# A change to a kernel

A Trainium2 kernel in Tile. Each change is traced through the code before it is run; then its result is given, and at the end why.

## The inputs

The reference program's inputs, by name, type and shape:

~~~text
x: float32 [4, 256, 48, 48]
L0_conv_w_qkv: float32 [1536, 256]
L0_conv_w_out: float32 [256, 512]
L0_conv_b_out: float32 [256]
L1_conv_w_h1: float32 [256, 1, 11, 3]
L1_conv_w_v1: float32 [256, 1, 3, 11]
L1_conv_w_h2: float32 [256, 1, 11, 3]
L1_conv_w_v2: float32 [256, 1, 3, 11]
L1_conv_bn_gamma: float32 [256]
L1_conv_bn_beta: float32 [256]
L1_conv_bn_mean: float32 [256]
L1_conv_bn_var: float32 [256]
L2_conv_theta_w: float32 [64, 256]
L2_conv_theta_b: float32 [64]
L2_conv_phi_w: float32 [64, 256]
L2_conv_phi_b: float32 [64]
L2_conv_g_w: float32 [64, 256]
L2_conv_g_b: float32 [64]
L2_conv_W_w: float32 [256, 64]
L2_conv_W_b: float32 [256]
L2_conv_bn_gamma: float32 [256]
L2_conv_bn_beta: float32 [256]
L3_conv_attn_w1: float32 [64, 256]
L3_conv_attn_w2: float32 [256, 64]
L3_conv_refine_w: float32 [256, 1, 3, 3]
L3_conv_refine_b: float32 [256]
~~~

## The kernel

This version passes the check below. Parts that the changes do not touch are left out, as marked.

~~~python
from contextlib import ExitStack
from itertools import chain
import concourse.bass as bass
import concourse.tile as tile
from concourse import mybir
from concourse.masks import make_identity
from concourse._compat import with_exitstack
F32 = mybir.dt.float32
AF = mybir.ActivationFunctionType
ALU = mybir.AluOpType
AX = mybir.AxisListType
P = 128
HW = 48
N = HW * HW
NK = 2
HEADS = 8
D = 64
NPAIR = HEADS // 2
JB = N // P
SL = 384
NSL = N // SL
# ... lines 22 to 25 left out
GN_EPS = 1e-5
BN_EPS = 1e-5
IN_EPS = 1e-5
SLOPE = 0.01
AS = 16
GRID = 13
PAD = 6
V_BOUT, V_G1, V_B1, V_M1, V_V1, V_WB, V_G2, V_B2, V_RB = range(9)
def _taps():
    at = set()
# ... lines 36 to 44 left out
    for _ in gen:
# ... lines 46 to 50 left out
L2C = NSL // 2
HALF = N // 2
LW = 2 * SL // P
SHIFT = {
# ... lines 55 to 61 left out
):
    nc = tc.nc
    B = x.shape[0]
    ctx = ExitStack()
    cpool = ctx.enter_context(tc.tile_pool(name="const", bufs=1))
    xpool = ctx.enter_context(tc.tile_pool(name="x", bufs=1))
    small = ctx.enter_context(tc.tile_pool(name="small", bufs=2))
# ... lines 69 to 72 left out
    def sc_tile():
        return ps_sc.tile([P, 2, 512], F32, tag="sc", name="sc")
    def pj_tile():
        return ps_pj.tile([P, 512], F32, tag="pj", name="pj")
    xv = x.rearrange("b (k p) n -> p k b n", p=P)
    ov = out.rearrange("b (k p) n -> p k b n", p=P)
    NX = B - 1
# ... lines 80 to 83 left out
    def load_x(b):
        parts = 3 if b == 0 else 1
        for i in range(parts):
            cols = slice(i * N // parts, (i + 1) * N // parts)
            for k in range(NK):
                eng = nc.scalar if b == 0 and k else nc.sync
# ... lines 90 to 93 left out
    vec = cpool.tile([P, 9, NK], F32, name="vec")
# ... lines 95 to 109 left out
    w2 = cpool.tile([D, NK * P], F32, name="w2")
# ... lines 111 to 119 left out
    mwy = cpool.tile([P, B, NK, 2], F32, name="mwy")
# ... lines 121 to 144 left out
    bst = cpool.tile([P, NK, B * NSL, 6], F32, name="bst")
    def rsqrt(o, i):
        nc.gpsimd.tensor_tensor(o, i, mhalf[:, : i.shape[1]], ALU.pow)
    GN_TICKS = NSL + 4
    of_k, clock = {}, {"t": -1}
    def gn(b, res, halves=range(NK), slices=range(NSL), first=False, placed=False):
# ... lines 151 to 181 left out
        def inverse():
            ps = columns()
            nc.tensor.matmul(ps[:, 0:NK], lhsT=gmat, rhs=res["sq"], start=True, stop=True)
            gv = small.tile([P, NK], F32, tag="gn_gv", name="gn_gv")
            nc.vector.tensor_scalar(gv, ps[:, 0:NK], GN_EPS, None, ALU.add)
            res["rs_"] = small.tile([P, NK], F32, tag="gn_rs", name="gn_rs", bufs=6)
            rsqrt(res["rs_"], gv)
# ... lines 189 to 229 left out
    rpool = main.enter_context(tc.tile_pool(name="rinv", bufs=1))
    lp = main.enter_context(tc.tile_pool(name="l1", bufs=1))
    HALVES = (slice(0, D), slice(D, P))
    def scores(u, j):
        ps = sc_tile()
# ... lines 235 to 246 left out
    def value(u, j, h):
        v = u["of"]["v"]
# ... lines 249 to 281 left out
    def total(u):
        ab = [pj_tile()[:, :SL] for _ in range(2)]
        for h, c in enumerate(HALVES):
            for r, out in zip(HALVES, ab):
                nc.tensor.matmul(
                    out[c], lhsT=ones[r], rhs=u["acc"][r, h, :], start=True, stop=True
                )
        if "shift" in u["of"]:
            rows = [op.tile([P, SL + 1], F32, tag="o", name="row")[:, :SL] for _ in ab]
        else:
            row = hpool.tile([P, 2, SL], F32, tag="half", name="row")
            rows = [row[:, i, :] for i in range(2)]
        for i in range(2):
            nc.scalar.copy(rows[i], ab[i])
        u["l6"] = small.tile([P, 2, LW], F32, tag="l6", name="l6")
        for c in HALVES:
            for i in range(2):
                nc.sync.dma_start(
                    u["l6"][c, i, :],
                    rows[i][c.start : c.start + 1, :].rearrange("o (p w) -> o p w", w=LW),
                )
# ... lines 303 to 320 left out
    def take(u):
        u["raw"] = rpool.tile([P, 2, SL], F32, tag="raw", name="raw")
        nc.scalar.copy(u["raw"], u["av"][:, :, :SL])
    def fold(u, eng):
        u["sum"] = u["o"]()
        eng.tensor_add(u["sum"], u["raw"][:, 0, :], u["raw"][:, 1, :])
    def divide(u, eng):
        o = u["sum"]
        eng.tensor_mul(o, o, u["rinv"])
        if "shift" in u["of"]:
            eng.tensor_scalar(o, o, u["of"]["shift"], None, ALU.add)
    def total_here(u):
        ps = pj_tile()
        for h, c in enumerate(HALVES):
# ... lines 335 to 337 left out
        u["l"] = ps
    def note(u):
        two = small.tile([P, 2], F32, tag="two", name="two")
        nc.vector.tensor_reduce(two[:, 0:1], u["l"][:, :SL], AX.X, ALU.add)
# ... lines 342 to 348 stand in the diff
        for _, fn in taps_due[:n]:
            fn()
        del taps_due[:n]
    FREE = 10**6
    EVICTED = (1, 2, 3, 4)
    AT_TOTAL, AT_FOLD, AT_INVERT, AT_DIVIDE, AT_AFTER = 3, 2, 5, 9, 11
    def last(u, t):
        take(u)
# ... lines 357 to 364 stand in the diff
                (fills, AT_TOTAL, lambda: total(u)), (due, AT_FOLD, lambda: fold(u, nc.gpsimd)),
                (due, AT_INVERT, lambda: invert(u)),
                (due, AT_DIVIDE, lambda: divide(u, nc.gpsimd)),
            ]
            after = AT_AFTER
        todo += [(fills, after, fn) for fn in u["after"]]
        for when, dt, fn in todo:
            when.setdefault(t + dt, []).append(fn)
    def attend(phases):
        groups = []
        for units, work, others in phases:
            for slot, fns in work.items():
                fills.setdefault(len(groups) + slot, []).extend(fns)
            st = {"others": [[gen, n, a, z, 0, 0] for gen, n, a, z in others], "at": 0}
            groups += [(u, g, st) for u in units for g in range(NG)]
        prev = None
        def lanes(some, st, t, ends):
            for lane in some:
                gen, n, a, z, done, ready = lane
                until = -(-n * (st["at"] + 1 - a) // (z - a))
                clock["final"] = final = st["at"] == z - 1
                while final or (done < until and t >= ready and not ends):
                    wait = next(gen, None)
                    if wait is None:
# ... lines 389 to 391 left out
        def do(table, t, which=lambda rank: True):
            jobs = [job if isinstance(job, tuple) else (5, job) for job in table.pop(t, ())]
            table[t] = [job for job in jobs if not which(job[0])]
            for rank, fn in sorted((job for job in jobs if which(job[0])), key=lambda job: job[0]):
                fn()
                if rank in EVICTED:
                    take_taps(1)
        for t, (u, g, st) in enumerate(groups):
            for j in range(g * G, (g + 1) * G):
                scores(u, j)
            do(fills, t, lambda rank: rank < 1)
            if prev is not None:
                add_up(*prev)
            do(due, t)
            ends = prev is not None and prev[1] == NG - 1
# ... lines 407 to 410 left out
            do(fills, t)
# ... lines 412 to 414 left out
            if prev is not None:
# ... lines 416 to 426 left out
        last(pu, len(groups))
        for t in sorted(set(due) | set(fills)):
            do(fills, t)
            do(due, t)
    wqv = wqkv.rearrange("(k p) (t c) -> p k t c", p=P, t=3)
    def project(b, norm, pair):
# ... lines 433 to 435 left out
        at = {}
# ... lines 437 to 445 left out
        def norms():
            w = at["w"]
            ps = pj_tile()
# ... lines 449 to 455 left out
            for k in range(NK):
                nc.scalar.activation(
                    w[:, k], w[:, k], AF.Identity, scale=norm["rs"][:, k : k + 1]
# ... lines 459 to 471 left out
        def qk(s, t):
            cols = slice(s * SL, (s + 1) * SL)
            to = pair["qk"[t]][:, cols]
# ... lines 475 to 521 left out
        def scale():
            n2 = small.tile([P, 2], F32, tag="n2", name="n2")
            nc.vector.tensor_reduce(n2, at["ss"], AX.X, ALU.add)
            nc.vector.tensor_scalar(n2, n2, 1e-24, None, ALU.max)
            rn = small.tile([P, 2], F32, tag="rn", name="rn")
            rsqrt(rn, n2)
            at["rn"] = rn
# ... lines 529 to 576 left out
            "scale": 1.0, "of": pair, "o": o_tile,
# ... lines 578 to 630 left out
    TURNS, ROUND, ROUND_TURNS = (2, 2, 3, 5, 6, 8), -1, (2, 4, 6, 8)
    def paced(gen):
        at, count, wait, turns = -9, 0, 0, TURNS
        while True:
            t, slot = clock["t"], clock["slot"]
            count = count if t == at else 0
# ... lines 637 to 639 left out
            if not clock["final"] and (t < at + wait or count >= most):
# ... lines 641 to 643 left out
            if wait is None:
                return
            at, count = t, count + 1
# ... lines 647 to 704 left out
    def strips(b, k, norm, res):
# ... lines 706 to 724 left out
        for n, taps in enumerate(ROUNDS):
# ... lines 726 to 729 left out
            to = bufs[(n + 1) % 3][:, :, 0]
            if last:
                res["acc"] = lp.tile([P, AS, AS], F32, tag="l1acc", name="l1acc")
                to = res["acc"].rearrange("p r c -> p (r c)")
# ... lines 734 to 739 left out
    def strips_pe(b, k, norm, res):
# ... lines 741 to 747 left out
        parts = wo.rearrange("p c n -> p (c n)").rearrange(
# ... lines 749 to 806 left out
    def gated(b, k, norm, res):
        acc = res["acc"]
        gate = lp.tile([P, AS, AS], F32, tag="gate", name="gate")
# ... lines 810 to 813 left out
        nc.scalar.activation(gate, acc, AF.Exp, bias=nb1[:, k : k + 1], scale=-1.0)
        yield 1
        nc.vector.tensor_scalar(gate, gate, 1.0, None, ALU.add)
        nc.vector.reciprocal(gate, gate)
        nc.vector.tensor_scalar(acc, gate, norm["nb"][:, k : k + 1], None, ALU.mult)
        nc.vector.tensor_scalar(
            gate, gate, norm["rs"][:, k : k + 1], 1.0, ALU.mult, ALU.add
# ... lines 821 to 823 left out
        up = gate.unsqueeze(3).to_broadcast([P, AS, AS, 3])
# ... lines 825 to 831 left out
    def project2(b, norm, s2):
        at = {}
        def start():
# ... lines 835 to 838 left out
            ps = pj_tile()
# ... lines 840 to 853 left out
            w = wqp.tile([P, NK, 3, P], F32, tag="w", name="w2")
            w = w.rearrange("p k t o -> p k (t o)")[:, :, : 3 * D]
            w = w.rearrange("p k (t d) -> p k t d", d=D)
            for k in range(NK):
                nc.scalar.activation(
                    w[:, k], w2c[:, k], AF.Identity, scale=norm["rs"][:, k : k + 1]
# ... lines 860 to 870 left out
        def both(s):
            ps = pj_tile()[:, :SL]
# ... lines 873 to 883 left out
            c = s % L2C
            nc.scalar.activation(
                s2["q"][HALVES[s // L2C], c * SL : (c + 1) * SL], ps[theta], AF.Identity,
                bias=at["bias"][theta, 0:1],
            )
        def g(s):
            ps = pj_tile()
# ... lines 891 to 898 left out
            nc.scalar.copy(
# ... lines 900 to 903 left out
                fetch(s + 2)
        return start, [[(1, lambda s=s: both(s)), (2, lambda s=s: g(s))] for s in range(NSL)]
    Y = {}
    def y_of(b):
# ... lines 908 to 915 stand in the diff
                nc.tensor.matmul(
                    out[cc], lhsT=Ww[r, c0 : c0 + D],
                    rhs=y_of(b)[r, c * SL : (c + 1) * SL], start=True, stop=True,
                )
        return [(c, ab[0]), (c + L2C, ab[1])]
# ... lines 921 to 931 stand in the diff
    def tap_matrices():
        xs = xsp.tile([P, NK, SL + 1], F32, tag="xs", name="taps3")
        xs = xs.rearrange("p k s -> p (k s)")[:, : NK * 3 * 4 * 32]
        made["taps3"] = taps3 = xs.rearrange("p (k d j o) -> p k d j o", k=NK, d=3, j=4)
        nc.gpsimd.memset(xs, 0.0)
        yield 1
        for (j, q), dc in SHIFT.items():
            r = slice(32 * q, 32 * q + 32)
            for k in range(NK):
                w = rfw[r, j, k, :].rearrange("p (d c) -> p d c", c=3)[:, :, dc : dc + 1]
                nc.gpsimd.tensor_tensor(
                    taps3[r, k, :, j, :],
                    ident[r, 32 * q : 32 * q + 32].unsqueeze(1).to_broadcast([32, 3, 32]),
                    w.to_broadcast([32, 3, 32]), ALU.mult,
                )
            yield 1
    def sample_means(b):
        for k in range(NK):
            nc.vector.bn_aggr(
                mwy[:, b, k, :],
                bst[:, k, b * NSL : (b + 1) * NSL, :].rearrange("p s f -> p (s f)"),
            )
    norms0 = [{} for _ in range(B)]
    norms1 = [{} for _ in range(B)]
    norms2 = [{"mv": mx[:, b]} for b in range(B)]
    pairs = [[{"p": p} for p in range(NPAIR)] for _ in range(B)]
    twos = [{} for _ in range(B)]
    def l1_all(b):
# ... lines 960 to 963 left out
        for _ in range(NSL - 1):
# ... lines 965 to 967 left out
        for _ in range(6):
# ... lines 969 to 973 left out
        for k in range(NK):
# ... lines 975 to 983 left out
            if k == 0:
                for s in range(NSL):
                    nc.vector.bn_stats(norm2["st"][:, k, s, :], X[b][:, k, s * SL : (s + 1) * SL])
# ... lines 987 to 989 left out
    def l1_last(b, ahead):
        norm, norm2 = norms1[b], norms2[b]
        res = [{} for _ in range(NK)]
# ... lines 993 to 996 left out
        def stats(k):
            for s in range(NSL):
                nc.vector.bn_stats(norm2["st"][:, k, s, :], X[b][:, k, s * SL : (s + 1) * SL])
# ... lines 1000 to 1021 left out
    l1 = [paced(l1_all(b)) for b in range(NX)]
    ahead = gn(B - 1, norms1[B - 1])
    lanes = l1_last(B - 1, ahead)
    def part(gen, n, last):
        while n > 0 or last:
            wait = next(gen, None)
            if wait is None:
# ... lines 1029 to 1034 left out
    def follow(start, slices, norm):
# ... lines 1036 to 1040 left out
        for c in range(L2C):
            while clock["t"] in taken:
                yield 1
            for _, fn in slices[c] + slices[c + L2C]:
                fn()
            yield 1
    def spread(work, fns, slots):
        for i, fn in enumerate(fns):
            work.setdefault(slots[i * len(slots) // len(fns)], []).append(fn)
# ... lines 1050 to 1052 left out
    def receive(s):
        cols = slice(s * SL, (s + 1) * SL)
        nc.sync.dma_start(X[NX][:, :, cols], xv[:, :, NX, cols])
# ... lines 1056 to 1062 left out
    for i, (b, p) in enumerate(order):
        work, others = {}, []
        if i + 1 < len(order):
            new = projs[i + 1]
            work[0] = [new["start"]]
            for s in range(NCH):
                work[NG * s + AT_CHUNK] = new["chunk"](s)
            for slot, fn in zip((n - 5, n - 3, n - 2, n - 1), new["scale"]):
                work[slot] = [fn]
            if i + 2 < len(order):
                work[n // 2] = [projs[i + 2]["prefetch"]]
                work[NG * (NCH - 1) + AT_CHUNK].append(projs[i + 2]["norms"])
        else:
            start, slices = project2(0, norms2[0], twos[0])
            work[1] = [start]
            for s in range(NSL):
                work[NG * s + AT_CHUNK] = slices[s]
        if (b, p) == (2, 0):
            for s in range(NSL):
                work.setdefault(s, []).append(lambda s=s: send(s))
                work.setdefault(s + NG, []).append(lambda s=s: receive(s))
        if (b, p) == (0, 0):
            for c in range(1, NX):
                work.setdefault(10 * c, []).append(lambda c=c: load_x(c))
            others.append((tap_weights(), WEIGHT_TICKS, 2, n - 2))
        if b > 0:
            end = n - 2 if p == NPAIR - 1 else n + 1
            others.append((l1[b - 1], FREE, 2 if p == 0 else 0, end))
        if (b, p) == (B - 1, NPAIR - 1):
            others.append((part(ahead, L1_AHEAD, False), L1_AHEAD, n - L1_AHEAD - 3, n))
        if p == 1 and b + 1 < B:
            others.append((gn(b + 1, norms0[b + 1], placed=True), NSL + 1, 0, n - 3 * NG))
        phases.append(([l0_unit(b, p, c, pairs[b][p]) for c in range(NCH)], work, others))
    n = L2C * NG
    for b in range(B):
        work, others = {}, []
        def stats(b, c):
            return [lambda k=k: w_stats(b, k, c) for k in range(NK)]
        if b > 0:
            spread(work, stats(b - 1, 1), [4, 5])
            spread(work, stats(b - 1, 2), [13, 14])
        if b + 1 < B:
            spread(work, stats(b, 0), [22, 23])
            start, slices = project2(b + 1, norms2[b + 1], twos[b + 1])
            if b + 2 < B:
                work[AT_TOTAL] = [(6, start)]
                for c in range(L2C):
                    work[NG * c + AT_PLACE] = slices[c] + slices[c + L2C]
            for gen in lanes:
                others.append((pace(gen), 1000, 4 if b == 0 else 0, n + 1))
            at = [s for s in range(n) if s in work or s % NG == AT_TOTAL]
            taken.update(b * n + len(order) * NCH * NG + s for s in at)
            if b + 2 == B:
                others.append((follow(start, slices, norms2[b + 1]), 1000, 0, n))
# ... lines 1117 to 1122 stand in the diff
    _drain(gn(0, norms0[0], first=True))
    projs[0]["norms"]()
    projs[0]["start"]()
    projs[1]["prefetch"]()
# ... lines 1127 to 1129 left out
        projs[0]["squares"](s)
    for fn in projs[0]["scale"]:
        fn()
    for s in range(NCH):
# ... lines 1134 to 1143 stand in the diff
    strict.enter_context(
        tc.manual_schedule(
            engines={
                mybir.EngineType.PE, mybir.EngineType.DVE, mybir.EngineType.Activation,
# ... lines 1148 to 1153 left out
    lp = l3.enter_context(tc.tile_pool(name="l3", bufs=1))
# ... lines 1155 to 1159 left out
    def cv_tile():
        return ps_cv.tile([P, 2, 512], F32, tag="cv", name="cv")
# ... lines 1162 to 1169 left out
    CH = (HB + 2) * W2
    CL = CH - 2
    pads = [lp.tile([P, W2 * W2], F32, tag=f"pad{i}", name=f"pad{i}") for i in range(4)]
    shifted = [lp.tile([P, 4, CH], F32, tag=f"sh{i}", name=f"sh{i}") for i in range(3)]
# ... lines 1174 to 1178 left out
    def w_product(i, c, ps):
        n, k = TILES[i]
        for j, cc in enumerate(HALVES):
            for h, r in enumerate(HALVES):
                c0 = k * P + j * D
                nc.tensor.matmul(
                    ps[cc, h, :SL], lhsT=Ww[r, c0 : c0 + D],
# ... lines 1186 to 1206 stand in the diff
    means = lp.tile([P, B, NK], F32, name="means")
    for k in range(NK):
        nc.vector.scalar_tensor_tensor(
            means[:, :, k], mwy[:, :, k, 0], sc2[:, k : k + 1], mx[:, :, k, 0], ALU.mult, ALU.add
        )
    all_b = bi2.unsqueeze(1).to_broadcast([P, B, NK])
# ... lines 1213 to 1219 stand in the diff
    gm = lp.tile([P, B, NK], F32, name="gm")
    edge = lp.tile([P, B, NK], F32, name="edge")
    minus = lp.tile([P, B, NK], F32, name="minus")
    dev = lp.tile([P, B, NK], F32, name="dev")
    dev2 = lp.tile([P, B, NK], F32, name="dev2")
    def edges():
        nc.vector.tensor_copy(gm.rearrange("p b k -> p (b k)"), of_groups)
        nc.vector.tensor_sub(edge, gm, all_b)
    def centres():
# ... lines 1229 to 1239 stand in the diff
            )
    def border(i):
        n, k = TILES[i]
        v = rows_of(i)
# ... lines 1244 to 1251 left out
    def square(i, c):
        n, k = TILES[i]
        if n not in squares3:
            squares3[n] = small.tile([P, NK, L2C], F32, tag="ssq", name="ssq")
        junk = lp.tile([P, GW], mybir.dt.bfloat16, tag="junk", name="junk3")
        nc.scalar.activation(
            junk.rearrange("p (h r c) -> p h r c", h=2, c=HW), inside(i, c), AF.Square,
# ... lines 1259 to 1323 stand in the diff
                self.rsa = small.tile([P, NK], F32, tag="rsa", name="rsa")
                nc.vector.tensor_mul(self.rsa, of["rs"], ga)
# ... lines 1326 to 1333 stand in the diff
            self.i, (n, self.k) = i, TILES[i]
            self.b = SEQ[n]
            self.chain = chains[n]
            self.z = XT[self.b][:, self.k, :]
            self.ps = {}
        def products(self, s):
            g, h = s // 2, s // L2C
            if s % 2 == 0:
                self.ps[g] = cv_tile()
            now["ps"] = self.ps[g][:, s % 2, SL:]
            out = self.ps[g][:, s % 2, :SL].rearrange("p (r c) -> p r c", c=HW)
            sh = shifted[(2 * self.i + h) % 3].rearrange("p j (r c) -> p j r c", c=W2)
            r0 = (s % L2C) * RS
            for dr in range(3):
                for j in range(4):
                    held = slice(0, HELD[j])
                    nc.tensor.matmul(
                        out[32 * j : 32 * j + 32], lhsT=made["taps3"][held, self.k, dr, j, :],
                        rhs=sh[held, j, r0 + dr : r0 + dr + RS, 0:HW],
# ... lines 1353 to 1363 left out
        def centre(self):
            self.c = small.tile([P, 1], F32, tag="in_c", name="in_c", bufs=3)
            nc.vector.tensor_scalar(self.c, self.st[:, 0, 0:1], -1.0 / GW, None, ALU.mult)
# ... lines 1367 to 1372 left out
        def moments(self):
            self.mv = mv = small.tile([P, 2], F32, tag="in_mv", name="in_mv")
            nc.vector.tensor_reduce(mv, self.st, AX.X, ALU.add)
            nc.vector.tensor_scalar(mv, mv, 1.0 / N, None, ALU.mult)
# ... lines 1377 to 1379 left out
            nc.vector.scalar_tensor_tensor(ve, d, -1.0, d, ALU.mult, ALU.mult)
            nc.vector.tensor_add(mv[:, 1:2], mv[:, 1:2], ve)
        def stats(self, s):
            if s == 0:
                self.bn = small.tile([P, NSL, 6], F32, tag="in_bn", name="in_bn")
            nc.vector.bn_stats(self.bn[:, s, :], self.ps[s // 2][:, s % 2, :SL])
        def aggregate(self):
            self.mv = small.tile([P, 2], F32, tag="in_mv", name="in_mv")
            nc.vector.bn_aggr(self.mv, self.bn.rearrange("p s f -> p (s f)"))
        def scales(self):
            k, ch = self.k, self.chain
            ve = small.tile([P, 1], F32, tag="in_ve2", name="in_ve2")
            nc.vector.tensor_scalar(
                ve, self.mv[:, 1:2], ch.rsa2[:, k : k + 1], IN_EPS, ALU.mult, ALU.add
            )
            self.ri = small.tile([P, 1], F32, tag="in_ri", name="in_ri")
            rsqrt(self.ri, ve)
            my = small.tile([P, 1], F32, tag="in_my", name="in_my")
            rb = vec[:, V_RB, k : k + 1]
            nc.vector.scalar_tensor_tensor(
                my, self.mv[:, 0:1], ch.rsa[:, k : k + 1], rb, ALU.mult, ALU.add
# ... lines 1401 to 1403 left out
        def shift(self):
            k = self.k
            self.sc = small.tile([P, 1], F32, tag="in_sc", name="in_sc")
            nc.vector.tensor_mul(self.sc, self.chain.rsa[:, k : k + 1], self.ri)
            self.sf = small.tile([P, 1], F32, tag="in_sf", name="in_sf")
            nc.vector.tensor_mul(self.sf, self.off, self.ri)
        def scale(self, g, fr=None):
            z = self.cols(g)
            if fr is not None:
                z = z.rearrange("p (h s) -> p h s", h=2)
            nc.scalar.activation(
                z, z if fr is None else fr[:, :, :SL], AF.Identity, bias=self.sf, scale=self.sc
            )
        def leak(self, g):
            z = self.cols(g)
            nc.vector.scalar_tensor_tensor(z, z, SLOPE, z, ALU.mult, ALU.max)
        def gain(self, g):
            z = self.cols(g).rearrange("p (r c) -> p r c", c=HW)
            r0 = 1 + 2 * RS * g
            nc.vector.scalar_tensor_tensor(
                z, rows_of(self.i)[:, r0 : r0 + 2 * RS, 1 : 1 + HW],
                bi2[:, self.k : self.k + 1], z, ALU.add, ALU.add,
            )
        def store(self, g, eng=None):
            (eng or nc.sync).dma_start(
                ov[:, self.k, self.b, g * GW : (g + 1) * GW], self.cols(g)
            )
# ... lines 1431 to 1457 stand in the diff
    for c in range(L2C):
        grow(1, c, ahead[c])
        if c + 1 < L2C:
# ... lines 1461 to 1476 stand in the diff
            held[c] = w_product(i, c, w_tile())
        for c in range(L2C):
            at(t - 9 + c, PRODUCT, lambda c=c: product(c))
            at(t - 9 + c, GROW, lambda c=c: grow(i, c, held[c]))
            at(t - 8 + c, SQUARE, lambda c=c: square(i, c))
        at(t - 9, PLACE, lambda: border(i))
    def put_tile(t, cv, final):
        for s in range(NSL):
            at(t + s, CONV, lambda s=s: cv.products(s))
        if final:
            for s in range(NSL - 1):
                at(t + s + 1, MOMENTS, lambda s=s: cv.stats(s))
            return
        for g in range(NG3):
            at(t + 2 * g + 2, EVICT, lambda g=g: cv.evict(g))
            at(t + 2 * g + 3, SQUARE, lambda g=g: cv.square(g))
        at(t + 3, FRONT, cv.centre)
# ... lines 1494 to 1506 stand in the diff
        if i > 1:
            put_before(t, i)
        if i:
# ... lines 1510 to 1520 stand in the diff
        if t == T - 1:
            cv = convs[-1]
            cv.stats(NSL - 1)
            cv.aggregate()
            cv.scales()
            cv.shift()
            for g in range(NG3):
                cv.scale(g, cv.ps[g])
                cv.leak(g)
                cv.gain(g)
                cv.store(g)
    said = nc.values_load(sound[0:1, 0:1])
# ... lines 1533 to 1555 left out
):
    nc = tc.nc
    B = x.shape[0]
    cpool = ctx.enter_context(tc.tile_pool(name="g_const", bufs=1))
    xpool = ctx.enter_context(tc.tile_pool(name="g_x", bufs=1))
    small = ctx.enter_context(tc.tile_pool(name="g_small", bufs=2))
# ... lines 1562 to 1564 left out
    def sc_tile():
        return ps_sc.tile([P, 2, 512], F32, tag="sc", name="sc")
    def pj_tile():
        return ps_pj.tile([P, 512], F32, tag="pj", name="pj")
# ... lines 1569 to 1575 left out
    vec = cpool.tile([P, 9, NK], F32, name="vec")
    nc.scalar.dma_start(vec, vecs)
    dw = cpool.tile([P, 4, NK, 33], F32, name="dw")
    nc.scalar.dma_start(dw, dww)
    thphi = cpool.tile([P, NK, P], F32, name="thphi")
    nc.scalar.dma_start(thphi, thphi_w.rearrange("(k p) o -> p k o", p=P))
    thphib = cpool.tile([D, 2], F32, name="thphib")
    nc.scalar.dma_start(thphib, thphi_b)
    gw = cpool.tile([P, NK, D], F32, name="gw")
    nc.scalar.dma_start(gw, g_w.rearrange("(k p) o -> p k o", p=P))
    gb = cpool.tile([P, D], F32, name="gb")
    nc.scalar.dma_start(gb, g_b.to_broadcast([P, D]))
    Ww = cpool.tile([P, NK * P], F32, name="Ww")
    for r in (0, D):
        nc.scalar.dma_start(Ww[r : r + D, :], W_w)
    w1 = cpool.tile([P, NK, D], F32, name="w1")
    nc.scalar.dma_start(w1, attn_w1.rearrange("(k p) o -> p k o", p=P))
    w2 = cpool.tile([D, NK * P], F32, name="w2")
    nc.scalar.dma_start(w2, attn_w2)
    rfw = cpool.tile([P, NK, 9], F32, name="rfw")
    nc.scalar.dma_start(rfw, refine_w)
    ident = cpool.tile([P, P], F32, name="ident")
    make_identity(nc, ident)
    gmat = cpool.tile([P, P], F32, name="gmat")
    nc.gpsimd.memset(gmat, 0.125)
    nc.gpsimd.affine_select(
        out=gmat, in_=gmat, compare_op=ALU.is_ge, fill=0.0, base=0,
        pattern=[[-8, 16], [0, 8]], channel_multiplier=1,
    )
    nc.gpsimd.affine_select(
        out=gmat, in_=gmat, compare_op=ALU.is_ge, fill=0.0, base=7,
        pattern=[[8, 16], [0, 8]], channel_multiplier=-1,
    )
    mhalf = cpool.tile([P, NK], F32, name="mhalf")
    nc.gpsimd.memset(mhalf, -0.5)
    def rsqrt(o, i):
        nc.gpsimd.tensor_tensor(o, i, mhalf[:, : i.shape[1]], ALU.pow)
    GN_TICKS = 8
    def gn(b, res):
# ... lines 1615 to 1624 left out
        ps = pj_tile()
# ... lines 1626 to 1634 left out
        ps = pj_tile()
        nc.tensor.matmul(ps[:, 0:NK], lhsT=gmat, rhs=sq, start=True, stop=True)
        gv = small.tile([P, NK], F32, tag="gn_gv", name="gn_gv")
# ... lines 1638 to 1681 left out
    def attend(units, pools):
# ... lines 1683 to 1703 left out
        def divide(u):
            r = u["odd"] * D
            s = D - r
            rinv = rpool.tile([P, 2, SL], F32, tag="rinv", name="rinv")
            nc.vector.reciprocal(rinv[r : r + D], u["av"][s : s + D, :, :SL])
            nc.vector.tensor_mul(
                u["o"].rearrange("p (h s) -> p h s", h=2), u["av"][r : r + D, :, :SL],
                rinv[r : r + D],
            )
        _drain(units[0]["prep"](units[0])[0])
        scores(units[0], 0)
        for i, u in enumerate(units):
            after = units[i + 1] if i + 1 < len(units) else None
            fills = list(u["fill"]())
# ... lines 1718 to 1720 left out
            total = sum(n for _, n in fills)
# ... lines 1722 to 1734 left out
    with ExitStack() as l0:
# ... lines 1736 to 1816 left out
        def l0_unit(b, pair, norm, h, c):
            cols = slice(c * IC, (c + 1) * IC)
            u = {"odd": h, "v0": h * D, "pt": {}}
            def prep(u):
                first = h == 0 and c == 0
# ... lines 1822 to 1866 left out
        for i, u in enumerate(units):
            def fill(i=i):
                if i and units[i - 1]["at"][2] == 1:
                    b, pair, _, c = units[i - 1]["at"]
# ... lines 1871 to 1877 left out
        b, pair, _, c = units[-1]["at"]
        _drain(out_proj(b, pair, c))
    ypool = ctx.enter_context(tc.tile_pool(name="g_y", bufs=1))
    y = ypool.tile([P, (B + 1) // 2, N], F32, name="y")
    bst = ypool.tile([P, NK, B * NSL, 6], F32, name="bst")
    with ExitStack() as l12:
        lp = l12.enter_context(tc.tile_pool(name="g_l1", bufs=1))
# ... lines 1885 to 1914 left out
        def layer1(b, k, norm):
# ... lines 1916 to 1967 left out
            gate = lp.tile([P, AS, AS], F32, tag="gate", name="gate")
# ... lines 1969 to 2031 left out
        def w_mul(b, k, s):
            r = (b % 2) * D
            ps = pj_tile()
            nc.tensor.matmul(
                ps[:, :SL], lhsT=Ww[r : r + D, k * P : (k + 1) * P],
                rhs=y_of(b)[:, s * SL : (s + 1) * SL], start=True, stop=True,
            )
            return ps
        def w_stats(b):
            for k in range(NK):
                for s in range(NSL):
                    ps = w_mul(b, k, s)
                    nc.vector.bn_stats(bst[:, k, b * NSL + s, :], ps[:, :SL])
                    yield
# ... lines 2046 to 2082 left out
        _drain(w_stats(B - 1))
    with ExitStack() as l3:
        lp = l3.enter_context(tc.tile_pool(name="g_l3", bufs=1))
        wk = l3.enter_context(tc.tile_pool(name="g_l3w", bufs=2))
        mv2 = lp.tile([P, NK, 2], F32, name="mv2")
        for k in range(NK):
            nc.vector.bn_aggr(mv2[:, k, :], bst[:, k].rearrange("p s f -> p (s f)"))
        sc2 = lp.tile([P, NK], F32, name="sc2")
        var2 = lp.tile([P, NK], F32, name="var2")
# ... lines 2092 to 2094 left out
        bi2 = lp.tile([P, NK], F32, name="bi2")
# ... lines 2096 to 2114 left out
        def before_conv(b):
# ... lines 2116 to 2136 left out
            hl = small.tile([D, 2], F32, tag="hl", name="hl")
# ... lines 2138 to 2206 left out
def kernel_body(tc, *args):
    sound = usual_path(tc, *args)
# ... lines 2209 to 2269 left out
~~~

## The check

Each version is built for the chip and then run in the instruction-level simulator with its race detector on. The run must end, and the outputs must be finite and agree with the reference within bounds. A version can fail by a data race, a semaphore race, a deadlock, NaN or inf, wrong values, a read of memory that it has not written, or a refusal by the build. The simulator fills memory that was never written with NaN and refuses most reads of bytes that still belong to an earlier tile. Tile gives a tile its slot at its first write; tiles of one tag take their slots in the order in which the code first writes them, while other ready work may be reordered; a deadlock over slots is found when the kernel is built.

## Change 1, to the kernel above

~~~diff
--- before.py
+++ after.py
@@ -342,7 +342,7 @@
         nc.vector.tensor_reduce(two[:, 1:2], u["l"][:, :SL], AX.X, ALU.min)
         nc.vector.tensor_add(lsum[:, 0:1], lsum[:, 0:1], two[:, 0:1])
         nc.vector.tensor_tensor(lmin[:, 0:1], lmin[:, 0:1], two[:, 1:2], ALU.min)
-    due, fills = {}, {}
+    due, fills, noted = {}, {}, []
     taps_due = []
     QUOTA = (1, 1, 0, 2, 2, 1, 2, 1, 2)
     def take_taps(n):
@@ -357,8 +357,12 @@
         if u.get("soon"):
             todo = [
                 (fills, 1, lambda: total_here(u)), (due, 2, lambda: fold(u, nc.vector)),
-                (due, 2, lambda: divide(u, nc.vector)), (due, 2, lambda: note(u)),
+                (due, 2, lambda: divide(u, nc.vector)),
             ]
+            if u.get("final"):
+                noted.append(lambda: note(u))
+            else:
+                todo.append((due, 2, lambda: note(u)))
             after = 3
         else:
             todo = [
@@ -908,8 +912,12 @@
         if b // 2 not in Y:
             Y[b // 2] = bigv.tile([P, 2, HALF], F32, tag="v", name="y")
         return Y[b // 2][:, b % 2, :]
-    def w_mul(b, k, c):
-        ab = [pj_tile()[:, :SL] for _ in range(2)]
+    def w_mul(b, k, c, wide=False):
+        if wide:
+            both = sc_tile()
+            ab = [both[:, i, :SL] for i in range(2)]
+        else:
+            ab = [pj_tile()[:, :SL] for _ in range(2)]
         for i, cc in enumerate(HALVES):
             for r, out in zip(HALVES, ab):
                 c0 = k * P + i * D
@@ -921,11 +929,19 @@
     def w_stats(b, k, c):
         for s, ps in w_mul(b, k, c):
             nc.vector.bn_stats(bst[:, k, b * NSL + s, :], ps)
+    mv3 = cpool.tile([P, NK, 2], F32, name="mv3")
+    var3 = cpool.tile([P, NK], F32, name="var3")
+    def earlier(k):
+        n = (B - 1) * NSL
+        nc.vector.bn_aggr(mv3[:, k, :], bst[:, k, :n].rearrange("p s f -> p (s f)"))
+        nc.vector.tensor_scalar(
+            var3[:, k : k + 1], mv3[:, k, 1:2], (B - 1) / B, BN_EPS, ALU.mult, ALU.add
+        )
     def l2_unit(b, c, s2):
         return {
             "pt": {}, "qc": slice(c * SL, (c + 1) * SL), "of": s2, "after": [],
             "paired": PAIRED if b == B - 1 else range(NG), "scale": D ** -0.5,
-            "soon": b == B - 1,
+            "soon": b == B - 1, "final": b == B - 1 and c == L2C - 1,
             "o": lambda: y_of(b)[:, c * SL : (c + 1) * SL],
         }
     made = {}
@@ -1117,6 +1133,8 @@
         else:
             spread(work, stats(b, 0), [16, 17])
             spread(work, stats(b, 1), [23, 24])
+            spread(work, [lambda n=n: sample_means(n) for n in range(NX)], [7, 10, 15])
+            spread(work, [lambda k=k: earlier(k) for k in range(NK)], [18, 21])
             others.append((tap_matrices(), 1 + len(SHIFT), 4, 22))
         phases.append(([l2_unit(b, c, twos[b]) for c in range(L2C)], work, others))
     projs[0]["prefetch"]()
@@ -1134,10 +1152,30 @@
         projs[0]["values"](s)
     projs[1]["norms"]()
     attend(phases)
-    for b in range(NX):
-        sample_means(b)
+    last_y = [w_mul(B - 1, k, L2C - 1, wide=True) for k in range(NK)]
     for k in range(NK):
-        w_stats(B - 1, k, L2C - 1)
+        for s, ps in last_y[k]:
+            nc.vector.bn_stats(bst[:, k, (B - 1) * NSL + s, :], ps)
+    sample_means(B - 1)
+    sc2 = cpool.tile([P, NK], F32, name="sc2")
+    bi2 = cpool.tile([P, NK], F32, name="bi2")
+    step = cpool.tile([P, NK], F32, name="step")
+    var2 = cpool.tile([P, NK], F32, name="var2")
+    nc.vector.tensor_sub(step, mwy[:, B - 1, :, 0], mv3[:, :, 0])
+    nc.vector.tensor_mul(var2, step, step)
+    nc.vector.scalar_tensor_tensor(
+        var3, mwy[:, B - 1, :, 1], 1.0 / B, var3, ALU.mult, ALU.add
+    )
+    nc.vector.scalar_tensor_tensor(
+        var2, var2, (B - 1) / B / B, var3, ALU.mult, ALU.add
+    )
+    rsqrt(sc2, var2)
+    nc.vector.scalar_tensor_tensor(
+        bi2, step, 1.0 / B, mv3[:, :, 0], ALU.mult, ALU.add
+    )
+    nc.vector.tensor_add(bi2, bi2, vec[:, V_WB, :])
+    nc.vector.tensor_sub(bi2, vec[:, V_WB, :], bi2)
+    noted[0]()
     strict.close()
     main.close()
     strict = ExitStack()
@@ -1186,21 +1224,9 @@
                     rhs=y_of(SEQ[n])[r, c * SL : (c + 1) * SL], start=True, stop=True,
                 )
         return ps
-    for sh in shifted:
-        nc.gpsimd.memset(sh[0:32, 2:4, :], 0.0)
+    nc.gpsimd.memset(shifted[0][0:32, 2:4, :], 0.0)
     first = [w_product(0, c, cv_tile()) for c in range(L2C)]
     ahead = [w_product(1, 0, w_tile())]
-    mv2 = lp.tile([P, NK, 2], F32, name="mv2")
-    for k in range(NK):
-        nc.vector.bn_aggr(mv2[:, k, :], bst[:, k].rearrange("p s f -> p (s f)"))
-    sc2 = lp.tile([P, NK], F32, name="sc2")
-    var2 = lp.tile([P, NK], F32, name="var2")
-    nc.vector.tensor_scalar(var2, mv2[:, :, 1], BN_EPS, None, ALU.add)
-    rsqrt(sc2, var2)
-    bi2 = lp.tile([P, NK], F32, name="bi2")
-    nc.vector.tensor_add(bi2, mv2[:, :, 0], vec[:, V_WB, :])
-    nc.vector.tensor_sub(bi2, vec[:, V_WB, :], bi2)
-    sample_means(B - 1)
     nc.vector.tensor_mul(sc2, sc2, vec[:, V_G2, :])
     nc.vector.tensor_mul(bi2, bi2, sc2)
     nc.vector.tensor_add(bi2, bi2, vec[:, V_B2, :])
@@ -1213,7 +1239,7 @@
     nc.vector.tensor_add(means, means, all_b)
     def columns_of(ps, n):
         return ps[:, 0, SL : SL + n]
-    of_groups = columns_of(first[0], B * NK)
+    of_groups = columns_of(first[L2C - 1], B * NK)
     nc.tensor.matmul(
         of_groups, lhsT=gmat, rhs=means.rearrange("p b k -> p (b k)"), start=True, stop=True
     )
@@ -1229,11 +1255,11 @@
         nc.vector.tensor_sub(minus, all_b, means)
         nc.vector.tensor_sub(dev, means, gm)
         nc.vector.tensor_mul(dev2, dev, dev)
-    def grow(i, c, ps):
+    def grow(i, c, ps, halves=range(2)):
         n, k = TILES[i]
         xs = XT[SEQ[n]][:, k, :].rearrange("p (h r c) -> p h r c", h=2, c=HW)
         to = inside(i, c)
-        for h in range(2):
+        for h in halves:
             nc.vector.scalar_tensor_tensor(
                 to[:, h], ps[:, h, :SL].rearrange("p (r c) -> p r c", c=HW),
                 sc2[:, k : k + 1], xs[:, h, c * RS : (c + 1) * RS, :], ALU.mult, ALU.add,
@@ -1259,65 +1285,82 @@
             bias=minus[:, SEQ[n], k : k + 1], accum_out=squares3[n][:, k, c : c + 1],
         )
     HELD = [96, 96, P, P]
-    def place(i, h, j, q, eng):
+    def place(i, h, j, q, how):
         to = shifted[(2 * i + h) % 3][32 * q : 32 * q + 32, j, :CL]
         c0 = h * HB * W2 + SHIFT[j, q]
         fr = pads[i % 4][32 * j : 32 * j + 32, c0 : c0 + CL]
-        if eng is nc.gpsimd:
-            eng.tensor_copy(to, fr)
+        if how == "sp":
+            nc.sync.dma_start(to, fr)
+        elif how == "act":
+            nc.scalar.copy(to, fr)
+        elif how == "pool":
+            nc.gpsimd.tensor_copy(to, fr)
         else:
-            eng.dma_start(to, fr)
-    def spread_out(i, h, own=None):
-        for j, q in SHIFT:
-            if q != j:
-                place(i, h, j, q, nc.sync)
+            nc.vector.tensor_copy(to, fr)
+    AWAY = [(0, 1), (2, 3), (0, 2), (2, 1), (1, 0), (3, 2), (1, 2), (3, 1)]
+    def spread_out(i, h):
+        for j, q in AWAY:
+            place(i, h, j, q, "sp")
         for j in range(4):
-            place(i, h, j, j, own or (nc.sync if h else nc.gpsimd))
+            place(i, h, j, j, ("sp", "act")[j % 2] if h else "pool")
+    def spread_first(h):
+        if h == 0:
+            how = dict(zip(AWAY, ("sp", "sp", "sp", "sp", "sp", "sp", "dve", "pool")))
+            how |= {(0, 0): "act", (1, 1): "act", (2, 2): "act", (3, 3): "pool"}
+        else:
+            how = dict.fromkeys(AWAY, "sp")
+            how |= {(0, 0): "act", (1, 1): "pool", (2, 2): "act", (3, 3): "pool"}
+        for (j, q), e in how.items():
+            place(0, h, j, q, e)
     class Chain:
         def __init__(self, n):
             self.n, self.b = n, SEQ[n]
         def steps(self):
             of, b = {}, self.b
-            def total(_):
+            def read(p):
+                of["raw"] = small.tile([P, NK], F32, tag="chain", name="chain")
+                n = 1 if p < P else NK
+                nc.scalar.copy(of["raw"][0:p, 0:n], of["ps"])
+                return of["raw"][0:p, 0:n]
+            def total():
                 of["sq"] = sq = small.tile([P, NK], F32, tag="gn_sq", name="gn_sq")
                 nc.vector.tensor_reduce(sq, squares3[self.n], AX.X, ALU.add)
                 nc.vector.scalar_tensor_tensor(
                     sq, sq, 1.0 / N, dev2[:, b, :], ALU.mult, ALU.add
                 )
-            def groups(ps):
-                of["ps"] = ps[:, 0:NK]
+            def groups():
+                of["ps"] = now["ps"][:, 0:NK]
                 nc.tensor.matmul(of["ps"], lhsT=gmat, rhs=of["sq"], start=True, stop=True)
-            def inverse(_):
+            def inverse():
                 gv = small.tile([P, NK], F32, tag="gn_gv", name="gn_gv")
-                nc.vector.tensor_scalar(gv, of["ps"], GN_EPS, None, ALU.add)
+                nc.vector.tensor_scalar(gv, of["raw"], GN_EPS, None, ALU.add)
                 of["rs"] = small.tile([P, NK], F32, tag="gn_rs", name="gn_rs", bufs=6)
                 rsqrt(of["rs"], gv)
-            def pooled(_):
+            def pooled():
                 of["pm"] = pm = small.tile([P, NK], F32, tag="pm", name="pm")
                 nc.vector.tensor_mul(pm, dev[:, b, :], of["rs"])
-            def first_layer(ps):
-                of["ps"] = ps[0:D, 0:1]
+            def first_layer():
+                of["ps"] = now["ps"][0:D, 0:1]
                 for k in range(NK):
                     nc.tensor.matmul(
                         of["ps"], lhsT=w1[:, k, :], rhs=of["pm"][:, k : k + 1],
                         start=k == 0, stop=k == NK - 1,
                     )
-            def hidden(_):
-                raw = small.tile([D, 1], F32, tag="hraw", name="hraw")
-                nc.vector.tensor_copy(raw, of["ps"])
+            def hidden():
+                raw = of["raw"][0:D, 0:1]
                 of["hl"] = hl = small.tile([D, 1], F32, tag="hl", name="hl")
                 nc.vector.scalar_tensor_tensor(hl, raw, SLOPE, raw, ALU.mult, ALU.max)
-            def second_layer(ps):
-                of["ps"] = ps[:, 0:NK]
+            def second_layer():
+                of["ps"] = now["ps"][:, 0:NK]
                 for k in range(NK):
                     nc.tensor.matmul(
-                        ps[:, k : k + 1], lhsT=w2[:, k * P : (k + 1) * P], rhs=of["hl"],
+                        of["ps"][:, k : k + 1], lhsT=w2[:, k * P : (k + 1) * P], rhs=of["hl"],
                         start=True, stop=True,
                     )
-            def gate(_):
+            def gate():
                 of["ga"] = small.tile([P, NK], F32, tag="ga", name="ga")
                 nc.scalar.activation(of["ga"], of["ps"], AF.Exp, scale=-1.0)
-            def scaled(_):
+            def scaled():
                 ga = of["ga"]
                 nc.vector.tensor_scalar(ga, ga, 1.0, None, ALU.add)
                 nc.vector.reciprocal(ga, ga)
@@ -1326,8 +1369,11 @@
                 self.rsa2 = small.tile([P, NK], F32, tag="rsa2", name="rsa2")
                 nc.vector.tensor_mul(self.rsa2, self.rsa, self.rsa)
             return [
-                (total, groups), (inverse, None), (pooled, first_layer), (hidden, second_layer),
-                (gate, scaled),
+                (0, FRONT, total), (0, SMALL, groups),
+                (1, FRONT, lambda: read(P)), (1, END, inverse),
+                (2, END, pooled), (2, AFTER, first_layer),
+                (3, AFTER, lambda: read(D)), (4, FRONT, hidden), (4, SMALL, second_layer),
+                (5, FRONT, gate), (5, END, scaled),
             ]
     class Conv:
         def __init__(self, i):
@@ -1431,27 +1477,34 @@
     sound = lp.tile([1, 1], mybir.dt.int32, name="sound")
     def judge():
         of = {}
-        def lows(_):
+        def lows():
             ok = lp.tile([P, 2, LW], F32, name="ok")
             nc.vector.tensor_scalar(ok[:, 0, :], lsum, SUM_HI, None, ALU.is_le)
             nc.vector.tensor_scalar(ok[:, 1, :], lmin, SUM_LO, None, ALU.is_ge)
             of["okm"] = lp.tile([P, 1], F32, name="okm")
             nc.vector.tensor_reduce(of["okm"], ok, AX.XY, ALU.min)
-        def count(ps):
-            of["ps"] = ps[0:1, 0:1]
+        def count():
+            of["ps"] = now["ps"][0:1, 0:1]
             nc.tensor.matmul(of["ps"], lhsT=of["okm"], rhs=ones[:, 0:1], start=True, stop=True)
-        def compare(_):
-            nc.vector.tensor_scalar(sound, of["ps"], P - 0.5, None, ALU.is_ge)
-        return [(lows, count), (compare, None)]
+        def read():
+            of["n"] = lp.tile([1, 1], F32, name="votes")
+            nc.scalar.copy(of["n"], of["ps"])
+        def compare():
+            nc.vector.tensor_scalar(sound, of["n"], P - 0.5, None, ALU.is_ge)
+        return [(0, FRONT, lows), (1, SMALL, count), (2, FRONT, read), (2, END, compare)]
     chains = [Chain(n) for n in range(B)]
     convs = [Conv(i) for i in range(len(TILES))]
-    grow(0, 0, first[0])
+    for c in range(L2C - 1):
+        grow(0, c, first[c], [0])
     edges()
     border(0)
-    for c in range(1, L2C):
-        grow(0, c, first[c])
-    for h in range(2):
-        spread_out(0, h, nc.scalar)
+    grow(0, L2C - 1, first[L2C - 1], [0])
+    spread_first(0)
+    for sh in shifted[1:]:
+        nc.gpsimd.memset(sh[0:32, 2:4, :], 0.0)
+    for c in range(L2C):
+        grow(0, c, first[c], [1])
+    spread_first(1)
     centres()
     for c in range(L2C):
         square(0, c)
@@ -1461,16 +1514,15 @@
             ahead.append(w_product(1, c + 1, cv_tile()))
         square(1, c)
     border(1)
-    FRONT, CONV, PRODUCT, GROW, EVICT, SMALL, MOMENTS, SQUARE, SCALE, LAST, PLACE, STORE = range(12)
+    FRONT, CONV, PRODUCT, GROW, EVICT, SMALL, MOMENTS, SQUARE = range(8)
+    SCALE, LAST, PLACE, STORE, END, AFTER = range(8, 14)
     events = {}
     def at(t, rank, fn):
         events.setdefault(t, []).append((rank, fn))
     now = {}
     def put_chain(t, parts):
-        for dt, (head, tail) in enumerate(parts):
-            at(t + dt, FRONT, lambda fn=head: fn(None))
-            if tail:
-                at(t + dt, SMALL, lambda fn=tail: fn(now["ps"]))
+        for dt, rank, fn in parts:
+            at(t + dt, rank, fn)
     def put_before(t, i):
         held = {}
         def product(c):
@@ -1494,13 +1546,16 @@
         at(t + 8, FRONT, cv.moments)
         at(t + 8, FRONT, cv.scales)
         at(t + 8, LAST, cv.shift)
+        soon = t + 2 * NSL == T
         for g in range(NG3):
-            at(t + 9 + g, SCALE, lambda g=g: cv.scale(g))
-            at(t + 10 + g, LAST, lambda g=g: cv.leak(g))
-            at(t + 10 + g, LAST, lambda g=g: cv.gain(g))
-            at(t + 11 + g, STORE, lambda g=g: cv.store(g))
+            at(t + 9 + (0 if soon else g), SCALE, lambda g=g: cv.scale(g))
+            dt = 10 + (min(g, 1) if soon else g)
+            at(t + dt, LAST, lambda g=g: cv.leak(g))
+            at(t + dt, LAST, lambda g=g: cv.gain(g))
+            at(t + dt + 1 - soon, STORE, lambda g=g: cv.store(g))
     def reload(k):
         nc.sync.dma_start(XT[0][:, k, :], x_out[:, k, :])
+    T = len(convs) * NSL
     for i, cv in enumerate(convs):
         t = i * NSL
         put_tile(t, cv, i == len(convs) - 1)
@@ -1510,11 +1565,10 @@
             for h in range(2):
                 at(max(0, t - 6 + 3 * h), PLACE, lambda i=i, h=h: spread_out(i, h))
         if i % NK == 0:
-            put_chain(t + 1, chains[i // NK].steps())
+            put_chain(t + 2, chains[i // NK].steps())
         if i < NK:
             at(t + 14, STORE, lambda k=cv.k: reload(k))
     put_chain(8, judge())
-    T = len(convs) * NSL
     for t in range(max(T, max(events) + 1)):
         for _, fn in sorted(events.get(t, ()), key=lambda job: job[0]):
             fn()
~~~

### Trace

1. Hunks, in order.
 - `noted` list. `last` defers `note(u)` for the unit with `"final"`.
 - `w_mul(..., wide)` can use one `sc` tile (two PSUM banks) in place of two `pj` tiles.
 - `mv3`, `var3` and `earlier(k)` are added in `cpool`.
 - New fills in the last layer-2 phase: `sample_means(n)` at [7, 10, 15], `earlier(k)` at [18, 21].
 - After `attend`: wide products, `bn_stats`, merged mean and variance into `sc2`, `bi2`, then `noted[0]()`.
 - Layer 3: only `shifted[0]` gets its memset at first. The old `mv2` block goes. `of_groups` moves to `first[L2C - 1]`.
 - `grow` takes `halves`. `place` takes an engine name. `AWAY` and `spread_first` are new.
 - `Chain.steps` and `judge` become (dt, rank, fn) triples, with copies out of PSUM through tag `chain` and `votes`.
 - The opening of tile 0: half 0 grown, border, half 0 spread, the other memsets, half 1 grown, half 1 spread.
 - Ranks `END` and `AFTER`. `put_chain` moves to t + 2. The `soon` timing of the last evicted tile changes. `T` moves up.

2. `noted`: does the closure keep its `u` and its PSUM? `u` is a parameter of `last`, so each call binds its own. `note` reads `u["l"]`, a `pj` tile from `total_here`. After that, the final products take `sc_tile()`, not `pj_tile()`, and `noted[0]()` precedes `main.close()`. The printed lines show no later `pj` write before the read.

3. Wide `w_mul`: `both[:, i, :SL]` is 384 fp32, 1536 bytes, inside a 2 KiB bank, since `sc` is `[P, 2, 512]`. Two tiles are written before either is read, so two slots are needed; the buffer count of `ps_sc` is in omitted lines. The results still map to slices `c` and `c + L2C`.

4. Fills: does any statistic get read too early? `w_stats(b-1, 2)` runs at 13 and 14. The guard `(b, p) == (2, 0)` and the three slots suit B = 4, NX = 3. Then `spread` puts n = 0, 1, 2 at 7, 10, 15, so sample 2 is aggregated after its last slice. `earlier` at 18 and 21 reads `bst[:, k, :18]`, all written by slot 14. Sample 3's slices 2 and 5 are written in the tail before `sample_means(B - 1)`.

5. Merged variance: is the algebra right? With m = B - 1, the total is (m/B)·var3 + (1/B)·var_last + (m/B²)·step². `var3` carries (m/B)·var + eps, the next line adds `1.0 / B` times the last variance, and the factor `(B - 1) / B / B` multiplies `step²`. The mean is `mv3 + step / B`. `bi2` becomes WB − (mean + WB), as the removed block had it. `rsqrt` on GpSimd has SBUF operands only. `sc2` and `bi2` now live in `cpool`, which outlives `main`.

6. `AWAY` against the coverage needed: `HELD = [96, 96, P, P]` gives j = 0 and 1 blocks q = 0..2, and j = 2 and 3 blocks q = 0..3. `AWAY` plus the diagonal gives q = 0, 1, 2 for j = 0 and 1, and q = 1, 2, 3 for j = 2 and 3. The block q = 0 of j = 2, 3 is the memset `sh[0:32, 2:4, :]`. Complete. `shifted[1]` gets its memset before `spread_first(1)`, and the two do not overlap anyway.

7. Engine copies in `spread_first(0)`: the eight names pair with eight entries, so (1, 2) goes to VectorE and (3, 1) to GpSimd, each moving 32 partitions between aligned quadrants. The GpSimd one reads 96..127 and writes 32..63. The Trainium skill does not settle whether that copy may cross cores; this stays open and the verdict does not lean on it.

8. Opening order: which rows of `pads[0]` exist when half 0 is spread? First the geometry. `SL` = 384 and `HW` = 48, so a slice is `RS` = 8 rows. `xs` is viewed `(h r c)` with h = 2, so h = 0 is image rows 0..23 and h = 1 rows 24..47. `gain` reads `rows_of(i)` from row 1 on, so image row r sits at padded row r + 1. Convolution slice s = 3 restarts at `r0` = 0 in the second shifted tile, whose source begins at `h * HB * W2`, hence HB = 24. `CH = (HB + 2) * W2` is 26 padded rows; with a one-pixel border W2 = 50, so CH = 1300 and CL = 1298.

9. What does `spread_first(0)` read? `fr = pads[i % 4][32 * j : 32 * j + 32, c0 : c0 + CL]` with h = 0 and `c0 = SHIFT[j, q]` in 0..2. For shift 0 that is elements 0..1297: padded rows 0..24 entirely and row 25 up to column 47. Row 25 is image row 24, the first row of half 1.

10. What has been written by then? The trips are `grow(0, 0, first[0], [0])`, `grow(0, 1, first[1], [0])`, `edges()`, `border(0)`, `grow(0, 2, first[2], [0])`. The three `grow` calls fill padded rows 1..8, 9..16, 17..24, columns 1..48. Row 25's interior comes only from `grow(0, 0, first[0], [1])`, in the loop after `spread_first(0)`.

11. Could `border(0)` supply it? Its body is partly omitted, but it is the one-value edge round the image, from `edge`; the interior of row 25 is image data, written by `grow`. Nor could Tile reorder the later `grow` ahead: a read traced before a write is a write-after-read, so the write waits for the copies. The old code grew both halves of all three chunks before spreading, which is the ordering that has gone.

12. Consequence: tile 0 is the first user of `pads[0]`, in pool `l3`, opened after `main` closed. Row 25 is therefore unwritten in this tile and may lie over bytes of closed pools. All twelve copies of half 0 read it. Were the read tolerated, `products(2)` with `r0` = 16, dr = 2 uses rows 18..25, and its last output row would take that filler.

13. Remaining places. `of_groups` in `first[2]` uses columns beyond SL; `edges` reads it before that tile's first `grow`. `Chain` reads PSUM one tick after each matmul, and `AFTER` ranks keep `pooled` and `hidden` ahead of their matmuls. `read(D)` copies `[0:64, 0:1]`, matching `ps[0:D, 0:1]`. `T` is set before `put_tile` can use it. No second finding.

14. Weighing: the read of padded row 25 before its write is certain on every schedule, because program order itself places it first. It is met at the opening of layer 3, before any output store there. The forecast is a refused or never-written read; NaN reaching the convolution would be the later sign of the same fault.

Verdict before the run: it reads memory that it has not written, or goes out of bounds (chance of passing: 5 in 100).

### Result

The version read memory that it had not written, or went out of bounds.

~~~text
RuntimeError: Attempt to read data for sbuf tensor pad0_32732 (id: 3625) accessed memory that's potentially conflicting with
  - qv_29746 (line 840, 
~~~

## Trying a fix

Steps 9 to 12 found this: `pad0_32732` is `pads[0]`, read by `spread_first(0)` where row 25 still holds bytes of `qv_29746`; the message is cut after "line 840,". Half 1 of chunk 0 must be grown before that spread, and only once.

~~~diff
--- before.py
+++ after.py
@@ -1496,5 +1496,5 @@
     convs = [Conv(i) for i in range(len(TILES))]
     for c in range(L2C - 1):
-        grow(0, c, first[c], [0])
+        grow(0, c, first[c], [0] if c else [0, 1])
     edges()
     border(0)
@@ -1503,5 +1503,5 @@
     for sh in shifted[1:]:
         nc.gpsimd.memset(sh[0:32, 2:4, :], 0.0)
-    for c in range(L2C):
+    for c in range(1, L2C):
         grow(0, c, first[c], [1])
     spread_first(1)
~~~

Chunk 0 now fills padded rows 1..8 and 25..32 before the first spread, so half 0 finds rows 1..25 written, with the edge from `border(0)`. The later loop fills 33..48 before the second spread. No tile is added and each `grow` still runs once per half. What remains is a second fault hidden behind this stop, in the chain timing or the final evictions; their printed ticks agree with the PSUM lifetimes, so a pass is likely. Chance of passing: 82 in 100.

The patched version passed the check.

The run confirms that the read of row 25 was the refused one and that no second fault stood behind it in this check; the patched version was not run on a chip. It cures the fault, since the data exists before it is copied. One more half-chunk is now grown ahead of `edges()` and the first copies. Any point after the writes of that half's inputs and ahead of `spread_first(0)` would have served. The words "only once" above ask more than correctness needs: `grow` reads `first[0]`, `sc2` and `XT` and writes the pad, so a second run here would write the same values.

## Why change 1 failed

The rule that decides is the check's own: most reads of bytes that still belong to an earlier tile are refused, and the copies of `spread_first(0)` are such reads. Before the change, both halves of all three chunks were grown ahead of either spread, so the halo row that half 0 borrows from half 1 was always there.

A chip would be harmed (not run). The code puts the copy before the write, and `products(2)` at `dr` = 2 uses rows 18 to 25, so stale bytes enter image row 23 of half 0's convolution.

The trace in hindsight. Steps 9 to 11 decided it, and their arithmetic holds on a recount.

Two side steps are wrong. Step 3 says that two slots are needed. With one slot the second product could wait for VectorE's `bn_stats` of the first, which do not depend on the second. Step 13 says "`AFTER` ranks keep `pooled` and `hidden` ahead of their matmuls". That holds for `pooled`, at (2, `END`) before `first_layer` at (2, `AFTER`). `hidden` is at (4, `FRONT`) and its matmul at (4, `SMALL`), so other ranks order that pair.

Steps 8 and 9 inferred the row width, HB and the range of `SHIFT`, whose definitions are left out; step 11 guessed at the omitted body of `border`. The rows that `grow` fills, in the trace and in the patch, rest on `inside`, which is left out too. The message and the passing run fit these readings. Steps 3 and 7 left the `ps_sc` count and the GpSimd copy open. The patched version keeps both, so the check accepts them; that settles nothing about the chip.

To carry over. When a producer is split into halves so that a consumer can start early, work out every element the consumer reads, halo row included, and find the calls that write them earlier in program order.
